# A change to a kernel

A Trainium2 kernel in Tile for eight cores. Each change is traced through the code before it is run; then its result is given, and at the end why.

## The inputs

From the reference program:

~~~python
kernel_name = 'mk_xattn_seq_d1_seqx_r4_661fa9'
~~~

The reference program's inputs, by name, type and shape, before any split over the cores:

~~~text
x: bfloat16 [32, 256, 256]
ctx_768: bfloat16 [32, 256, 192]
L0_xattn_Wq1: bfloat16 [256, 1024]
L0_xattn_Wk1: bfloat16 [256, 1024]
L0_xattn_Wv1: bfloat16 [256, 1024]
L0_xattn_Wo1: bfloat16 [1024, 256]
L0_xattn_bo1: bfloat16 [256]
L0_xattn_Wq2: bfloat16 [256, 1024]
L0_xattn_Wk2: bfloat16 [192, 1024]
L0_xattn_Wv2: bfloat16 [192, 1024]
L0_xattn_Wo2: bfloat16 [1024, 256]
L0_xattn_bo2: bfloat16 [256]
L0_xattn_Wp: bfloat16 [256, 2048]
L0_xattn_bp: bfloat16 [2048]
L0_xattn_W2: bfloat16 [1024, 256]
L0_xattn_b2: bfloat16 [256]
L0_xattn_g1: bfloat16 [256]
L0_xattn_be1: bfloat16 [256]
L0_xattn_g2: bfloat16 [256]
L0_xattn_be2: bfloat16 [256]
L0_xattn_g3: bfloat16 [256]
L0_xattn_be3: bfloat16 [256]
~~~

## The kernel

This version passes the check below.

~~~python
import concourse.bass as bass
from concourse import mybir
from concourse.masks import make_identity
ACT = mybir.ActivationFunctionType
ALU = mybir.AluOpType
F32 = mybir.dt.float32
BF = mybir.dt.bfloat16
NB = 4
H = 16
EPS = 1e-5
P = "L0_xattn_"
GROUPS = ((0, 1, 2), (3, 4, 5), (6, 7))
def input_shard_spec():
    c = ("core_a", "core_b", "hbm")
    return {"x": (c, None, None), "ctx_768": (c, None, None)}
def kernel(tc, ins, outs):
    nc = tc.nc
    out = outs[0]
    pe, act, dve, pool, sp = nc.tensor, nc.scalar, nc.vector, nc.gpsimd, nc.sync
    with (
        tc.block(name="main", schedule_with_timeline_sim=True),
        tc.sbuf_pool(name="const", bufs=1) as cp,
        tc.sbuf_pool(name="work", bufs=2) as wp,
        tc.sbuf_pool(name="att", bufs=2) as ap_,
    ):
        x_sb = cp.tile([128, NB, 2, 256], BF, name="x_sb")
        c_sb = cp.tile([128, NB, 2, 192], BF, name="c_sb")
        def xload(b):
            sp.dma_start(out=x_sb[:, b], in_=ins["x"][b].rearrange("(t p) d -> p t d", p=128))
        def cload(b):
            sp.dma_start(out=c_sb[:, b], in_=ins["ctx_768"][b].rearrange("(t p) d -> p t d", p=128))
        def wload(name, eng, kp=128, split=1):
            w = ins[P + name]
            K, N = w.shape
            t = cp.tile([kp, K // kp, N], BF, name="w_" + name)
            n = N // split
            for s in range(split):
                eng.dma_start(out=t[:, :, s * n:(s + 1) * n],
                              in_=w[:, s * n:(s + 1) * n].rearrange("(k p) n -> p k n", p=kp))
            return t
        def colload(name, n, eng):
            t0 = cp.tile([128, n], BF, name="cb_" + name)
            with nc.allow_non_contiguous_dma(reason="tiny column vectors"):
                eng.dma_start(out=t0[:], in_=ins[P + name][:].rearrange("(k p) -> p k", p=128))
            t = cp.tile([128, n], F32, name="cf_" + name)
            pool.tensor_copy(t[:], t0[:])
            return t
        def rowload(name, eng):
            t = cp.tile([128, 256], BF, name="rb_" + name)
            eng.dma_start(out=t[:], in_=ins[P + name][:].partition_broadcast(128))
            return t
        xload(0)
        g1, be1 = colload("g1", 2, act), colload("be1", 2, act)
        ident = cp.tile([128, 128], BF, name="ident")
        make_identity(nc, ident[:])
        mhalf = cp.tile([128, 2], F32, name="mhalf")
        dve.memset(mhalf[:], -0.5)
        Wq1 = wload("Wq1", act)
        Wk1 = wload("Wk1", sp)
        Wv1 = wload("Wv1", act)
        xload(1)
        cload(0)
        Wk2 = wload("Wk2", sp, 96)
        Wv2 = wload("Wv2", sp, 96)
        Wo1 = wload("Wo1", sp)
        bo1 = rowload("bo1", sp)
        g2, be2 = colload("g2", 2, sp), colload("be2", 2, sp)
        Wq2 = wload("Wq2", sp)
        xload(2)
        cload(1)
        bo2 = rowload("bo2", sp)
        Wo2 = wload("Wo2", sp)
        g3, be3 = colload("g3", 2, sp), colload("be3", 2, sp)
        xload(3)
        cload(2)
        cload(3)
        Wp = wload("Wp", sp)
        W2 = wload("W2", sp)
        bp = colload("bp", 16, sp)
        b2 = rowload("b2", sp)
        evn = [0]
        def evac(o, i):
            evn[0] += 1
            if evn[0] % 2:
                act.copy(o, i)
            else:
                dve.tensor_copy(o, i)
        x1s, x2b = {}, cp.tile([128, NB, 2, 256], F32, name="x2b")
        h3T = cp.tile([128, 2, NB * 256], BF, name="h3T")
        att_in = {}
        with tc.psum_pool(name="ps", bufs=1) as ps:
            def fill(dt=F32):
                return ps.tile([128, 512 if dt == F32 else 1024], dt, name="f", tag="f", bufs=2)
            def layernorm_T(src, g, be, hT, col0):
                mv = wp.tile([128, 2, 2], F32, name="mv", bufs=4)
                for t in range(2):
                    st = wp.tile([128, 6], F32, name="st", bufs=4)
                    dve.bn_stats(st[:], src[:, t])
                    dve.bn_aggr(mv[:, t], st[:])
                ve = wp.tile([128, 2], F32, name="ve", bufs=4)
                rs = wp.tile([128, 2], F32, name="rs", bufs=4)
                pool.tensor_scalar_add(ve[:], mv[:, :, 1], EPS)
                pool.tensor_tensor(rs[:], ve[:], mhalf[:], ALU.pow)
                pt = fill(BF)
                for t in range(2):
                    h = wp.tile([128, 256], BF, name="h", bufs=4)
                    dve.tensor_scalar(h[:], src[:, t], mv[:, t, 0:1], rs[:, t:t + 1], ALU.subtract, ALU.mult)
                    for k in range(2):
                        c0 = k * 256 + t * 128
                        pe.transpose(pt[:, c0:c0 + 128], h[:, k * 128:(k + 1) * 128], ident[:])
                for k in range(2):
                    dve.tensor_scalar(hT[:, k, col0:col0 + 256], pt[:, k * 256:(k + 1) * 256],
                                      g[:, k:k + 1], be[:, k:k + 1], ALU.mult, ALU.add)
            def projT(W, rhs, nk, dst):
                def one(j):
                    pt = fill()
                    for m in range(2):
                        mm = 2 * j + m
                        for k in range(nk):
                            pe.matmul(pt[:, m * 256:(m + 1) * 256], W[:, k, mm * 128:(mm + 1) * 128], rhs[:, k],
                                      start=(k == 0), stop=(k == nk - 1))
                    evac(dst[:, 2 * j:2 * j + 2].rearrange("p a b -> p (a b)"), pt[:])
                return [lambda j=j: one(j) for j in range(4)]
            def projV(W, lhs, nk, dst):
                def one(t, half):
                    pt = fill()
                    for k in range(nk):
                        pe.matmul(pt[:], lhs[:, k, t * 128:(t + 1) * 128], W[:, k, half * 512:(half + 1) * 512],
                                  start=(k == 0), stop=(k == nk - 1))
                    evac(dst[:, t, half * 8:half * 8 + 8, 0:64], pt[:].rearrange("p (h d) -> p h d", d=64))
                return [lambda t=t, half=half: one(t, half) for half in range(2) for t in range(2)]
            def newV(name):
                V = ap_.tile([128, 2, H, 65], BF, name=name)
                pool.memset(V[:, :, :, 64:65], 1.0)
                return V
            def stA(b):
                hT = wp.tile([128, 2, 256], BF, name="hT")
                qT = ap_.tile([128, 8, 256], BF, name="qT")
                kT = ap_.tile([128, 8, 256], BF, name="kT")
                V = newV("V")
                att_in[b, 1] = (qT, kT, V)
                qs, ks, vs = projT(Wq1, hT, 2, qT), projT(Wk1, hT, 2, kT), projV(Wv1, hT, 2, V)
                return [lambda: layernorm_T(x_sb[:, b], g1, be1, hT, 0), qs[0], ks[0], vs[0], vs[1], qs[1], ks[1],
                        qs[2], ks[2], vs[2], vs[3], qs[3], ks[3]]
            def stKV2(b):
                cT = wp.tile([96, 2, 256], BF, name="cT")
                qT = ap_.tile([128, 8, 256], BF, name="qT2")
                kT = ap_.tile([128, 8, 256], BF, name="kT2")
                V = newV("V2")
                att_in[b, 2] = (qT, kT, V)
                def ct():
                    pt = fill(BF)
                    for t in range(2):
                        for k in range(2):
                            c0 = k * 256 + t * 128
                            pe.transpose(pt[0:96, c0:c0 + 128], c_sb[:, b, t, k * 96:(k + 1) * 96], ident[:])
                    dve.tensor_copy(cT[:].rearrange("p a b -> p (a b)"), pt[0:96, 0:512])
                return [ct] + projT(Wk2, cT, 2, kT) + projV(Wv2, cT, 2, V)
            def oproj(oT, Wo, resid, dst):
                pt = fill()
                for qt in range(2):
                    for c in range(8):
                        pe.matmul(pt[:, qt * 256:(qt + 1) * 256], oT[:, c, qt * 128:(qt + 1) * 128], Wo[:, c],
                                  start=(c == 0), stop=(c == 7))
                dve.tensor_tensor(dst.rearrange("p a b -> p (a b)"), pt[:], resid.rearrange("p a b -> p (a b)"), ALU.add)
            def stC(b, oTs):
                def c0():
                    xb = wp.tile([128, 2, 256], F32, name="xb")
                    pool.tensor_tensor(xb[:], x_sb[:, b], bo1[:].unsqueeze(1).broadcast_to([128, 2, 256]), ALU.add)
                    x1 = wp.tile([128, 2, 256], F32, name="x1", bufs=3)
                    x1s[b] = x1
                    oproj(oTs[b, 1], Wo1, xb[:], x1[:])
                h2T = wp.tile([128, 2, 256], BF, name="h2T")
                qT = att_in[b, 2][0]
                return [c0, lambda: layernorm_T(x1s[b][:], g2, be2, h2T, 0)] + projT(Wq2, h2T, 2, qT)
            def stE(b, oTs):
                def e0():
                    x1b = wp.tile([128, 2, 256], F32, name="x1b")
                    pool.tensor_tensor(x1b[:], x1s[b][:], bo2[:].unsqueeze(1).broadcast_to([128, 2, 256]), ALU.add)
                    x2 = wp.tile([128, 2, 256], F32, name="x2")
                    oproj(oTs[b, 2], Wo2, x1b[:], x2[:])
                    layernorm_T(x2[:], g3, be3, h3T, b * 256)
                    pool.tensor_tensor(x2b[:, b], x2[:], b2[:].unsqueeze(1).broadcast_to([128, 2, 256]), ALU.add)
                return [e0]
            def stAtt(b, layer, oTs):
                oT = ap_.tile([128, 8, 256], BF, name="oT")
                oTs[b, layer] = oT
                st = {}
                def unit(grp, gi, p):
                    qT, kT, V = att_in[b, layer]
                    if gi == 0:
                        st["pv"] = [ps.tile([128, 512], F32, name="pv", tag="pv", bufs=2) for _ in range(2)]
                    pv = st["pv"]
                    S = ps.tile([128, 1024], F32, name="s", tag="s", bufs=2)
                    S4 = S[:].rearrange("p (h k q) -> p h k q", h=2, k=2)
                    for kt in range(2):
                        for h in range(2):
                            pe.matmul(S4[:, h, kt], kT[64 * h:64 * h + 64, p, kt * 128:(kt + 1) * 128],
                                      qT[64 * h:64 * h + 64, p], start=True, stop=True)
                    E = ap_.tile([128, 2, 2, 256], BF, name="E", bufs=4)
                    act.activation(E[:].rearrange("p h k q -> p (h k q)"), S[:], ACT.Exp, scale=0.125)
                    for qt in range(2):
                        for h in range(2):
                            c0 = (2 * gi + h) * 65
                            for kt in range(2):
                                pe.matmul(pv[qt][:, c0:c0 + 65], E[:, h, kt, qt * 128:(qt + 1) * 128],
                                          V[:, kt, 2 * p + h], start=(kt == 0), stop=(kt == 1))
                    if gi == len(grp) - 1:
                        n = 2 * len(grp)
                        o = ap_.tile([128, 2, 384], BF, name="o", bufs=3)
                        for qt in range(2):
                            v3 = pv[qt][:, 0:n * 65].rearrange("p (h d) -> p h d", d=65)
                            rc = wp.tile([128, 8], F32, name="rc", bufs=4)
                            dve.reciprocal(rc[:, 0:n], v3[:, :, 64])
                            dve.tensor_tensor(o[:, qt, 0:n * 64].rearrange("p (h d) -> p h d", d=64), v3[:, :, 0:64],
                                              rc[:, 0:n].unsqueeze(2).broadcast_to([128, n, 64]), ALU.mult)
                        pt = fill(BF)
                        for g in range(len(grp)):
                            for qt in range(2):
                                c0 = g * 256 + qt * 128
                                pe.transpose(pt[:, c0:c0 + 128], o[:, qt, g * 128:(g + 1) * 128], ident[:])
                        dve.tensor_copy(oT[:, grp[0]:grp[0] + len(grp)].rearrange("p a b -> p (a b)"), pt[:, 0:n * 128])
                return [lambda grp=grp, gi=gi, p=p: unit(grp, gi, p) for grp in GROUPS for gi, p in enumerate(grp)]
            def weave(units, fills):
                n, done = len(units), 0
                for i, u in enumerate(units):
                    u()
                    want = (len(fills) * (i + 1)) // n
                    for f in fills[done:want]:
                        f()
                    done = want
            oTs = {}
            for f in stA(0):
                f()
            weave(stAtt(0, 1, oTs), stA(1))
            weave(stAtt(1, 1, oTs), stKV2(0) + stC(0, oTs))
            weave(stAtt(0, 2, oTs), stA(2) + stKV2(1)[:1] * 0 + [])
            kv1 = stKV2(1)
            weave(stAtt(2, 1, oTs), stC(1, oTs) + kv1 + stE(0, oTs))
            weave(stAtt(1, 2, oTs), stA(3))
            kv2 = stKV2(2)
            weave(stAtt(3, 1, oTs), stC(2, oTs) + kv2 + stE(1, oTs))
            kv3 = stKV2(3)
            weave(stAtt(2, 2, oTs), stC(3, oTs) + kv3)
            weave(stAtt(3, 2, oTs), stE(2, oTs))
            for f in stE(3, oTs):
                f()
        mine = cp.tile([128, NB, 2, 256], BF, name="mine")
        every = cp.tile([128, 8, NB, 512], BF, name="every")
        with (
            tc.psum_pool(name="ps2", bufs=1, reuse_waits="tile") as ps,
            tc.collective(replica_groups=[list(range(8))], shared_outs=[every[:]], sems=4) as cc,
        ):
            for g in range(2):
                rhs = [h3T[:, k, g * 512:(g + 1) * 512] for k in range(2)]
                fT = ap_.tile([128, 8, 512], BF, name="fT", bufs=1)
                for m in range(8):
                    pg = ps.tile([128, 512], F32, name="pg", bufs=3)
                    pa = ps.tile([128, 512], F32, name="pa", bufs=3)
                    for half, pt in ((1, pg), (0, pa)):
                        mm = m + 8 * half
                        for k in range(2):
                            pe.matmul(pt[:], Wp[:, k, mm * 128:(mm + 1) * 128], rhs[k], start=(k == 0), stop=(k == 1))
                    ge = wp.tile([128, 512], BF, name="ge", bufs=3)
                    act.activation(ge[:], pg[:], ACT.Gelu, bias=bp[:, 8 + m:9 + m])
                    dve.scalar_tensor_tensor(fT[:, m], pa[:], bp[:, m:m + 1], ge[:], ALU.add, ALU.mult)
                for bb in range(2):
                    b = 2 * g + bb
                    pt = ps.tile([128, 512], F32, name="py", bufs=2)
                    for t in range(2):
                        for c in range(8):
                            pe.matmul(pt[:, t * 256:(t + 1) * 256],
                                      fT[:, c, bb * 256 + t * 128:bb * 256 + t * 128 + 128], W2[:, c],
                                      start=(c == 0), stop=(c == 7))
                    dve.tensor_tensor(mine[:, b].rearrange("p a b -> p (a b)"), pt[:],
                                      x2b[:, b].rearrange("p a b -> p (a b)"), ALU.add)
                    cc.remote_dma_broadcast_einops(every[:, :, b], mine[:, b].rearrange("p t d -> p (t d)"),
                                                   remote_sem=cc.sems[b], repeat="R p f -> S p R f")
                    cc.wait_inc(cc.sems[b], 16, acquire=[every[:, :, b]])
                    o4 = out.rearrange("(r b) (t p) d -> b t p r d", b=NB, p=128)
                    e4 = every[:, :, b].rearrange("p r (t d) -> t p r d", t=2)
                    for t in range(2):
                        (sp, act)[t].dma_start(out=o4[b, t], in_=e4[t])
~~~

## The check

Each version is built for the chip and then run in the instruction-level simulator with its race detector on. The run must end, and the outputs must be finite and agree with the reference within bounds. A version can fail by a data race, a semaphore race, a deadlock, NaN or inf, wrong values, a read of memory that it has not written, or a refusal by the build. The simulator fills memory that was never written with NaN and refuses most reads of bytes that still belong to an earlier tile. Tile gives a tile its slot at its first write; tiles of one tag take their slots in the order in which the code first writes them, while other ready work may be reordered; a deadlock over slots is found when the kernel is built.

## Change 1, to the kernel above

~~~diff
--- before.py
+++ after.py
@@ -78,20 +78,20 @@
         W2 = wload("W2", sp)
         bp = colload("bp", 16, sp)
         b2 = rowload("b2", sp)
-        evn = [0]
-        def evac(o, i):
-            evn[0] += 1
-            if evn[0] % 2:
+        x1s = {}
+        xb = cp.tile([128, NB, 2, 256], F32, name="xb")
+        x2b = xb
+        h3T = cp.tile([128, 2, NB * 256], BF, name="h3T")
+        att_in, oTs = {}, {}
+        def evac(o, i, who):
+            if who == "a":
                 act.copy(o, i)
             else:
                 dve.tensor_copy(o, i)
-        x1s, x2b = {}, cp.tile([128, NB, 2, 256], F32, name="x2b")
-        h3T = cp.tile([128, 2, NB * 256], BF, name="h3T")
-        att_in = {}
-        with tc.psum_pool(name="ps", bufs=1) as ps:
+        with tc.psum_pool(name="ps", bufs=1) as ps, tc.manual_schedule(engines={mybir.EngineType.PE}):
             def fill(dt=F32):
                 return ps.tile([128, 512 if dt == F32 else 1024], dt, name="f", tag="f", bufs=2)
-            def layernorm_T(src, g, be, hT, col0):
+            def ln_stats(src):
                 mv = wp.tile([128, 2, 2], F32, name="mv", bufs=4)
                 for t in range(2):
                     st = wp.tile([128, 6], F32, name="st", bufs=4)
@@ -101,151 +101,200 @@
                 rs = wp.tile([128, 2], F32, name="rs", bufs=4)
                 pool.tensor_scalar_add(ve[:], mv[:, :, 1], EPS)
                 pool.tensor_tensor(rs[:], ve[:], mhalf[:], ALU.pow)
+                h = wp.tile([128, 2, 256], BF, name="h", bufs=4)
+                for t in range(2):
+                    dve.tensor_scalar(h[:, t], src[:, t], mv[:, t, 0:1], rs[:, t:t + 1], ALU.subtract, ALU.mult)
+                return h
+            def ln_T(h, g, be, hT, col0):
                 pt = fill(BF)
-                for t in range(2):
-                    h = wp.tile([128, 256], BF, name="h", bufs=4)
-                    dve.tensor_scalar(h[:], src[:, t], mv[:, t, 0:1], rs[:, t:t + 1], ALU.subtract, ALU.mult)
-                    for k in range(2):
+                for k in range(2):
+                    for t in range(2):
                         c0 = k * 256 + t * 128
-                        pe.transpose(pt[:, c0:c0 + 128], h[:, k * 128:(k + 1) * 128], ident[:])
+                        pe.transpose(pt[:, c0:c0 + 128], h[:, t, k * 128:(k + 1) * 128], ident[:])
                 for k in range(2):
                     dve.tensor_scalar(hT[:, k, col0:col0 + 256], pt[:, k * 256:(k + 1) * 256],
                                       g[:, k:k + 1], be[:, k:k + 1], ALU.mult, ALU.add)
-            def projT(W, rhs, nk, dst):
-                def one(j):
+            def projT(W, rhs, dst):
+                def one(j, who):
                     pt = fill()
                     for m in range(2):
                         mm = 2 * j + m
-                        for k in range(nk):
+                        for k in range(2):
                             pe.matmul(pt[:, m * 256:(m + 1) * 256], W[:, k, mm * 128:(mm + 1) * 128], rhs[:, k],
-                                      start=(k == 0), stop=(k == nk - 1))
-                    evac(dst[:, 2 * j:2 * j + 2].rearrange("p a b -> p (a b)"), pt[:])
-                return [lambda j=j: one(j) for j in range(4)]
-            def projV(W, lhs, nk, dst):
-                def one(t, half):
+                                      start=(k == 0), stop=(k == 1))
+                    evac(dst[:, 2 * j:2 * j + 2].rearrange("p a b -> p (a b)"), pt[:], who)
+                return [(0.525, lambda who, j=j: one(j, who)) for j in range(4)]
+            def projV(W, lhs, dst):
+                def one(t, half, who):
                     pt = fill()
-                    for k in range(nk):
+                    for k in range(2):
                         pe.matmul(pt[:], lhs[:, k, t * 128:(t + 1) * 128], W[:, k, half * 512:(half + 1) * 512],
-                                  start=(k == 0), stop=(k == nk - 1))
-                    evac(dst[:, t, half * 8:half * 8 + 8, 0:64], pt[:].rearrange("p (h d) -> p h d", d=64))
-                return [lambda t=t, half=half: one(t, half) for half in range(2) for t in range(2)]
+                                  start=(k == 0), stop=(k == 1))
+                    evac(dst[:, t, half * 8:half * 8 + 8, 0:64], pt[:].rearrange("p (h d) -> p h d", d=64), who)
+                return [(0.525, lambda who, t=t, half=half: one(t, half, who)) for half in range(2) for t in range(2)]
             def newV(name):
                 V = ap_.tile([128, 2, H, 65], BF, name=name)
                 pool.memset(V[:, :, :, 64:65], 1.0)
                 return V
             def stA(b):
+                h = ln_stats(x_sb[:, b])
+                pool.tensor_tensor(xb[:, b, 0], x_sb[:, b, 0], bo1[:], ALU.add)
+                pool.tensor_tensor(xb[:, b, 1], x_sb[:, b, 1], bo1[:], ALU.add)
                 hT = wp.tile([128, 2, 256], BF, name="hT")
                 qT = ap_.tile([128, 8, 256], BF, name="qT")
                 kT = ap_.tile([128, 8, 256], BF, name="kT")
                 V = newV("V")
                 att_in[b, 1] = (qT, kT, V)
-                qs, ks, vs = projT(Wq1, hT, 2, qT), projT(Wk1, hT, 2, kT), projV(Wv1, hT, 2, V)
-                return [lambda: layernorm_T(x_sb[:, b], g1, be1, hT, 0), qs[0], ks[0], vs[0], vs[1], qs[1], ks[1],
-                        qs[2], ks[2], vs[2], vs[3], qs[3], ks[3]]
+                qs, ks, vs = projT(Wq1, hT, qT), projT(Wk1, hT, kT), projV(Wv1, hT, V)
+                return [(0.26, lambda who: ln_T(h, g1, be1, hT, 0))] + qs + ks + vs
             def stKV2(b):
                 cT = wp.tile([96, 2, 256], BF, name="cT")
                 qT = ap_.tile([128, 8, 256], BF, name="qT2")
                 kT = ap_.tile([128, 8, 256], BF, name="kT2")
                 V = newV("V2")
                 att_in[b, 2] = (qT, kT, V)
-                def ct():
+                def ct(who):
                     pt = fill(BF)
                     for t in range(2):
                         for k in range(2):
                             c0 = k * 256 + t * 128
                             pe.transpose(pt[0:96, c0:c0 + 128], c_sb[:, b, t, k * 96:(k + 1) * 96], ident[:])
-                    dve.tensor_copy(cT[:].rearrange("p a b -> p (a b)"), pt[0:96, 0:512])
-                return [ct] + projT(Wk2, cT, 2, kT) + projV(Wv2, cT, 2, V)
-            def oproj(oT, Wo, resid, dst):
+                    evac(cT[:].rearrange("p a b -> p (a b)"), pt[0:96, 0:512], "v")
+                return [(0.26, ct)] + projT(Wk2, cT, kT) + projV(Wv2, cT, V)
+            def oproj(oT, Wo, qt, resid, dst):
                 pt = fill()
-                for qt in range(2):
-                    for c in range(8):
-                        pe.matmul(pt[:, qt * 256:(qt + 1) * 256], oT[:, c, qt * 128:(qt + 1) * 128], Wo[:, c],
-                                  start=(c == 0), stop=(c == 7))
-                dve.tensor_tensor(dst.rearrange("p a b -> p (a b)"), pt[:], resid.rearrange("p a b -> p (a b)"), ALU.add)
-            def stC(b, oTs):
-                def c0():
-                    xb = wp.tile([128, 2, 256], F32, name="xb")
-                    pool.tensor_tensor(xb[:], x_sb[:, b], bo1[:].unsqueeze(1).broadcast_to([128, 2, 256]), ALU.add)
-                    x1 = wp.tile([128, 2, 256], F32, name="x1", bufs=3)
-                    x1s[b] = x1
-                    oproj(oTs[b, 1], Wo1, xb[:], x1[:])
+                for c in range(8):
+                    pe.matmul(pt[:, 0:256], oT[:, c, qt * 128:(qt + 1) * 128], Wo[:, c], start=(c == 0), stop=(c == 7))
+                dve.tensor_tensor(dst[:, qt], pt[:, 0:256], resid[:, qt], ALU.add)
+            def stO1(b):
+                x1 = wp.tile([128, 2, 256], F32, name="x1", bufs=3)
+                hs = {}
+                def o(qt):
+                    oproj(oTs[b, 1], Wo1, qt, xb[:, b], x1)
+                    if qt == 1:
+                        hs["h"] = ln_stats(x1)
+                        x1b = wp.tile([128, 2, 256], F32, name="x1b", bufs=3)
+                        for t in range(2):
+                            pool.tensor_tensor(x1b[:, t], x1[:, t], bo2[:], ALU.add)
+                        x1s[b] = x1b
+                return [(1.05, lambda who: o(0)), (1.05, lambda who: o(1))], hs
+            def stQ2(b, hs):
                 h2T = wp.tile([128, 2, 256], BF, name="h2T")
-                qT = att_in[b, 2][0]
-                return [c0, lambda: layernorm_T(x1s[b][:], g2, be2, h2T, 0)] + projT(Wq2, h2T, 2, qT)
-            def stE(b, oTs):
-                def e0():
-                    x1b = wp.tile([128, 2, 256], F32, name="x1b")
-                    pool.tensor_tensor(x1b[:], x1s[b][:], bo2[:].unsqueeze(1).broadcast_to([128, 2, 256]), ALU.add)
-                    x2 = wp.tile([128, 2, 256], F32, name="x2")
-                    oproj(oTs[b, 2], Wo2, x1b[:], x2[:])
-                    layernorm_T(x2[:], g3, be3, h3T, b * 256)
-                    pool.tensor_tensor(x2b[:, b], x2[:], b2[:].unsqueeze(1).broadcast_to([128, 2, 256]), ALU.add)
-                return [e0]
-            def stAtt(b, layer, oTs):
-                oT = ap_.tile([128, 8, 256], BF, name="oT")
-                oTs[b, layer] = oT
-                st = {}
-                def unit(grp, gi, p):
-                    qT, kT, V = att_in[b, layer]
-                    if gi == 0:
-                        st["pv"] = [ps.tile([128, 512], F32, name="pv", tag="pv", bufs=2) for _ in range(2)]
-                    pv = st["pv"]
-                    S = ps.tile([128, 1024], F32, name="s", tag="s", bufs=2)
-                    S4 = S[:].rearrange("p (h k q) -> p h k q", h=2, k=2)
+                return [(0.26, lambda who: ln_T(hs["h"], g2, be2, h2T, 0))] + projT(Wq2, h2T, att_in[b, 2][0])
+            def stO2(b):
+                x2 = wp.tile([128, 2, 256], F32, name="x2")
+                hs = {}
+                def o(qt):
+                    oproj(oTs[b, 2], Wo2, qt, x1s[b], x2)
+                    if qt == 1:
+                        hs["h"] = ln_stats(x2)
+                        for t in range(2):
+                            pool.tensor_tensor(x2b[:, b, t], x2[:, t], b2[:], ALU.add)
+                return ([(1.05, lambda who: o(0)), (1.05, lambda who: o(1))],
+                        [(0.26, lambda who: ln_T(hs["h"], g3, be3, h3T, b * 256))])
+            def du_S(b, layer, j):
+                qT, kT, V = att_in[b, layer]
+                Es = []
+                Ss = [ps.tile([128, 2, 2, 256], F32, name="s", tag="s", bufs=2) for _ in range(2)]
+                for i, S in enumerate(Ss):
+                    p = 2 * j + i
                     for kt in range(2):
                         for h in range(2):
-                            pe.matmul(S4[:, h, kt], kT[64 * h:64 * h + 64, p, kt * 128:(kt + 1) * 128],
+                            pe.matmul(S[:, h, kt], kT[64 * h:64 * h + 64, p, kt * 128:(kt + 1) * 128],
                                       qT[64 * h:64 * h + 64, p], start=True, stop=True)
+                for S in Ss:
                     E = ap_.tile([128, 2, 2, 256], BF, name="E", bufs=4)
-                    act.activation(E[:].rearrange("p h k q -> p (h k q)"), S[:], ACT.Exp, scale=0.125)
-                    for qt in range(2):
-                        for h in range(2):
-                            c0 = (2 * gi + h) * 65
-                            for kt in range(2):
-                                pe.matmul(pv[qt][:, c0:c0 + 65], E[:, h, kt, qt * 128:(qt + 1) * 128],
-                                          V[:, kt, 2 * p + h], start=(kt == 0), stop=(kt == 1))
-                    if gi == len(grp) - 1:
-                        n = 2 * len(grp)
-                        o = ap_.tile([128, 2, 384], BF, name="o", bufs=3)
-                        for qt in range(2):
-                            v3 = pv[qt][:, 0:n * 65].rearrange("p (h d) -> p h d", d=65)
-                            rc = wp.tile([128, 8], F32, name="rc", bufs=4)
-                            dve.reciprocal(rc[:, 0:n], v3[:, :, 64])
-                            dve.tensor_tensor(o[:, qt, 0:n * 64].rearrange("p (h d) -> p h d", d=64), v3[:, :, 0:64],
-                                              rc[:, 0:n].unsqueeze(2).broadcast_to([128, n, 64]), ALU.mult)
-                        pt = fill(BF)
-                        for g in range(len(grp)):
-                            for qt in range(2):
-                                c0 = g * 256 + qt * 128
-                                pe.transpose(pt[:, c0:c0 + 128], o[:, qt, g * 128:(g + 1) * 128], ident[:])
-                        dve.tensor_copy(oT[:, grp[0]:grp[0] + len(grp)].rearrange("p a b -> p (a b)"), pt[:, 0:n * 128])
-                return [lambda grp=grp, gi=gi, p=p: unit(grp, gi, p) for grp in GROUPS for gi, p in enumerate(grp)]
-            def weave(units, fills):
-                n, done = len(units), 0
-                for i, u in enumerate(units):
-                    u()
-                    want = (len(fills) * (i + 1)) // n
-                    for f in fills[done:want]:
-                        f()
-                    done = want
-            oTs = {}
-            for f in stA(0):
-                f()
-            weave(stAtt(0, 1, oTs), stA(1))
-            weave(stAtt(1, 1, oTs), stKV2(0) + stC(0, oTs))
-            weave(stAtt(0, 2, oTs), stA(2) + stKV2(1)[:1] * 0 + [])
-            kv1 = stKV2(1)
-            weave(stAtt(2, 1, oTs), stC(1, oTs) + kv1 + stE(0, oTs))
-            weave(stAtt(1, 2, oTs), stA(3))
-            kv2 = stKV2(2)
-            weave(stAtt(3, 1, oTs), stC(2, oTs) + kv2 + stE(1, oTs))
+                    act.activation(E[:].rearrange("p h k q -> p (h k q)"), S[:].rearrange("p h k q -> p (h k q)"),
+                                   ACT.Exp, scale=0.125)
+                    Es.append(E)
+                return Es
+            def du_PV(b, layer, p, E):
+                V = att_in[b, layer][2]
+                pv = ps.tile([128, 512], F32, name="pv", tag="pv", bufs=2)
+                for qt in range(2):
+                    for h in range(2):
+                        c0 = (2 * qt + h) * 65
+                        for kt in range(2):
+                            pe.matmul(pv[:, c0:c0 + 65], E[:, h, kt, qt * 128:(qt + 1) * 128], V[:, kt, 2 * p + h],
+                                      start=(kt == 0), stop=(kt == 1))
+                v3 = pv[:, 0:260].rearrange("p (a d) -> p a d", d=65)
+                rc = wp.tile([128, 4], F32, name="rc", bufs=4)
+                dve.reciprocal(rc[:], v3[:, :, 64])
+                o = ap_.tile([128, 2, 128], BF, name="o", bufs=4)
+                dve.tensor_tensor(o[:].rearrange("p q (h d) -> p (q h) d", d=64), v3[:, :, 0:64],
+                                  rc[:].unsqueeze(2).broadcast_to([128, 4, 64]), ALU.mult)
+                return pv, o
+            def du_T(b, layer, p, pv, o):
+                tt = pv[:, 384:512].bitcast(BF)
+                for qt in range(2):
+                    pe.transpose(tt[:, qt * 128:(qt + 1) * 128], o[:, qt], ident[:])
+                dve.tensor_copy(oTs[b, layer][:, p], tt)
+            fillq = []
+            turn = [0]
+            def take(budget, who):
+                i = 0
+                while fillq and budget > 0.2:
+                    c, f = fillq.pop(0)
+                    f(who[min(i, len(who) - 1)])
+                    budget -= c
+                    i += 1
+            pend = {}
+            def finish_T():
+                if "T" in pend:
+                    for args in pend.pop("T"):
+                        du_T(*args)
+            def du(b, layer, j, fills):
+                fillq.extend(fills)
+                per = sum(c for c, _ in fillq)
+                finish_T()
+                Es = du_S(b, layer, j) if b is not None else None
+                prev = pend.pop("E", None)
+                take(per * 0.25, "v")
+                Ts = []
+                if prev:
+                    pb, pl, pj, pE = prev
+                    Ts.append((pb, pl, 2 * pj, *du_PV(pb, pl, 2 * pj, pE[0])))
+                    take(per * 0.25, "v")
+                    Ts.append((pb, pl, 2 * pj + 1, *du_PV(pb, pl, 2 * pj + 1, pE[1])))
+                take(100, "a")
+                if Ts:
+                    pend["T"] = Ts
+                if Es:
+                    pend["E"] = (b, layer, j, Es)
+            def slot(b, layer, *fills):
+                if b is not None:
+                    oTs[b, layer] = ap_.tile([128, 8, 256], BF, name="oT", bufs=3)
+                for j, f in enumerate(fills):
+                    du(b, layer, j, f)
+            for i, (c, f) in enumerate(stA(0)):
+                f("av"[i % 2])
+            a1, kv0 = stA(1), stKV2(0)
+            slot(0, 1, a1[:5], a1[5:9], a1[9:13], kv0[:5])
+            a2 = stA(2)
+            (o, hs), kv1 = stO1(0), stKV2(1)
+            q = stQ2(0, hs)
+            slot(1, 1, kv0[5:9], o, a2[:5], q[:3] + a2[5:7])
+            o, hs = stO1(1)
+            slot(0, 2, q[3:] + a2[7:9], o, a2[9:13], kv1[:5])
+            (p, l), a3 = stO2(0), stA(3)
+            q = stQ2(1, hs)
+            slot(2, 1, kv1[5:9], p, q, a3[:4] + l)
+            (o, hs), kv2 = stO1(2), stKV2(2)
+            slot(1, 2, a3[4:9], o, a3[9:13], kv2[:5])
+            p, l = stO2(1)
+            q = stQ2(2, hs)
             kv3 = stKV2(3)
-            weave(stAtt(2, 2, oTs), stC(3, oTs) + kv3)
-            weave(stAtt(3, 2, oTs), stE(2, oTs))
-            for f in stE(3, oTs):
-                f()
-        mine = cp.tile([128, NB, 2, 256], BF, name="mine")
+            slot(3, 1, kv2[5:9], q, p, kv3[:5] + l)
+            o, hs = stO1(3)
+            q = stQ2(3, hs)
+            slot(2, 2, kv3[5:7], o, kv3[7:9], q[:3])
+            p, l = stO2(2)
+            slot(3, 2, q[3:], p, [], l)
+            slot(None, 0, [], [])
+            p, l = stO2(3)
+            for c, f in p + l:
+                f("v")
+        mine = x_sb
         every = cp.tile([128, 8, NB, 512], BF, name="every")
         with (
             tc.psum_pool(name="ps2", bufs=1, reuse_waits="tile") as ps,
~~~

### Trace

1. Hunks in order.
 - `evac` takes a `who` argument instead of a counter.
 - `xb` moves from "work" to "const" as [128,4,2,256] F32, and `x2b = xb`.
 - PE comes under `tc.manual_schedule`.
 - `layernorm_T` splits into `ln_stats` (tag `h`, now [128,2,256], bufs 4) and `ln_T`.
 - `oproj` works per `qt`. `stC`/`stE` become `stO1`, `stQ2`, `stO2`; `x1b` has bufs 3.
 - Attention becomes `du_S`, `du_PV`, `du_T`: tag `s` takes two tiles per unit, `pv` holds one head pair, and the transposes land in `pv[:, 384:512].bitcast(BF)`. `o` has bufs 4 and `oT` bufs 3.
 - `weave` becomes `slot`/`du`/`take`.
 - `mine = x_sb`.

2. PSUM space: `f` 2 x 1 bank, `s` 2 x 2 banks, `pv` 2 x 1 bank. That is 8 banks of 2 KiB, exactly the 16 KiB per partition the Trainium skill gives. The layout fills it without excess.

3. SBUF in bytes per partition.
 - const: x_sb 4096, c_sb 3072, weights 9 x 4096 + 8192 = 45056, rows 1536, ident 256, xb 8192, h3T 4096, every 32768. Sum 99072.
 - att: four q/k tags 32768, V and V2 16640, oT 12288, E 8192, o 2048, fT 8192. Sum 80128.
 - work: h 4096, hT, cT and h2T 6144, x1 6144, x1b 6144, x2 4096, ge 3072. Sum 29696.
 - Total 208896 plus about 1.2 KB of small tiles. The old sums are 103168 + 78592 + 29696 = 211456 plus the same small tiles. The new version is 2560 bytes smaller and stays below about 208 KiB.

4. Score tile: `S` is [128,2,2,256] F32, so `S[:, h, kt]` puts h in bank h of the tile. Operands at partitions 0 and 64 are different row tiles, and different row tiles of one tiling mode must not write one bank and quadrant together. They write separate banks, with both kt halves of a bank from the same row tile.

5. `pv` indices: `c0 = (2 * qt + h) * 65` gives 0, 65, 130, 195. All 260 columns are written before `v3` is read. Each two-matmul group closes before the next `start` clears the bank's bits, and clearing keeps the data. `o` rearranged `p q (h d) -> p (q h) d` has strides 128 and 64, so (q h) merges and matches a = 2*qt+h. `oT[:, p]` then holds heads 2p and 2p+1, as `Wo[:, c]` expects.

6. Does the transpose into columns 384:512 destroy live sums? It starts at byte 1536, after byte 1040, and 128 F32 words give 256 bf16 columns in aligned pairs. It reads `o`, which DVE makes from `pv`, so the sums have already been read. Output and input are both bf16. Clearing the written bits harms nothing that will still accumulate.

7. Run one `du`. Order: `finish_T`, `du_S` with exps, fills, `du_PV` of the previous pair, fills, second `du_PV`, remaining fills. Both `pv` slots are freed by the `tensor_copy` in `finish_T` before two new ones are written. E: pair j+1 is written while pair j is live, making four slots; pair j+2 comes after pair j's PV. `s`: both earlier tiles have their exps in the preceding `du`. `o` allows four with at most two waiting for transpose plus two new. The loops fit PE's pinned order.

8. Are q, k and V complete before use? `du_S` precedes the fills of its own unit, so the tight cases are slot(0,2) and slot(3,2).
 - slot(0,2): `q[:3]` in slot(1,1) j=3 holds ln, chunks 0-1 and chunks 2-3; `q[3:]` runs at j=0 of slot(0,2) and gives 4-7. j=0 reads 0-1, j=1 reads 2-3, j=2 reads 4-5. `kv0[:5]` and `kv0[5:9]` are earlier still.
 - slot(2,1): a2 finishes with `a2[9:13]` at slot(0,2) j=2. slot(3,1): a3 finishes at slot(1,2) j=2.
 - slot(1,2): q(1) at slot(2,1) j=2 and kv1 at j=0. slot(2,2): q(2) at slot(3,1) j=1 and kv2 at j=0.
 - slot(3,2): `kv3[7:9]` at slot(2,2) j=2, `q[3:]` at its own j=0, same as the first case.
 `take(100, "a")` empties `fillq` each unit, so nothing slips further.

9. Is `oT` complete for the output projection? Pair 3 is scored at j=3, gets PV in the next slot's j=0, and is transposed by `finish_T` at the next j=1. Every `o` or `p` fill sits at j=1 or j=2, after that `finish_T`. For (3,2), `slot(None, 0, [], [])` supplies one `du` for PV and one for the transposes before `p + l`. `hs["h"]` is set by `o(1)` ahead of each `ln_T`.

10. Slot reuse, tag by tag, asking whether the old tile's last reader precedes the new first write.
 - `oT` fourth tile (2,1), written at slot(2,1) j=2: (0,1) was read at slot(1,1) j=1. The last, (3,2): (1,2) was read at slot(3,1) j=2.
 - `qT(2)` at slot(1,1) j=2 against scores ending at slot(0,1) j=3; `qT2(3)` at slot(2,2) j=3 against slot(1,2) j=3; `kT2(3)` at slot(3,1) j=3 against the same. All are in order.
 - `h`: A0, A1, A2, O1(0), O1(1), A3, O2(0) and so on; A3 follows `a1[0]`, O2(0) follows `a2[0]`, O2(1) follows q(1).
 - `x1b(3)` at slot(2,2) j=1 against O2(0) at slot(2,1) j=1. cT, hT, h2T and x2 clear likewise.

11. One exception: `newV` runs `pool.memset` at construction. `stA(2)` comes before slot(1,1), yet V(0) is still read by PV of pair 3 in slot(1,1) j=0. `stKV2(3)` comes before slot(3,1) while V2(1) is read in slot(3,1) j=0. Can this lock? The memset waits for a release that depends on all of V(0)'s accessors. PE work before those readers consists of `du_T`, `du_S(1,1,0)` and `kv0[5:7]`; V2(0)'s ones were set earlier. None needs a Pool instruction later than the V(2) memset: `x1b` comes only at j=1. For V2(3) the fills are `kv2[5:9]`, with the same answer. Even if Pool kept code order, no cycle forms, and Pool is not among the pinned engines.

12. Aliases. `x2b[:, b, t]` is written after `x2`, whereas `xb[:, b]` was last read in O1(b), on which layer 2 depends. Pool's write and DVE's read are tracked on one tile. `mine[:, b]` overwrites `x_sb[:, b]` after its `ln_stats` and `xb` readers; shape and dtype equal the removed tile's. `every` and the semaphores are unchanged.

13. Operand legality: Pool touches SBUF only (`xb`, `x1b`, `x2b`, memsets). `oproj` adds one PSUM and one SBUF input on DVE. bf16 PSUM outputs come from transposes alone. The internals of `manual_schedule` are not printed.

14. Weighing: no data is read before its producer, PSUM fits exactly, and PE's fixed order agrees with the slot order. The riskiest access is the early `pool.memset(V[:, :, :, 64:65], 1.0)` against V(0)'s late readers. It is closed by `take`/`du_PV` in slot(1,1) j=0 needing nothing behind that memset. The forecast is a pass, with some doubt left for the unseen scheduler.

Verdict before the run: it passes the check (chance of passing: 80 in 100).

### Result

The version passed the check.

## Why change 1 passed

A near version read memory that it had not written, or went out of bounds:

~~~text
concourse.bass_interp.WorkerFailure: Worker process crashed during simulation: 1 (exit code 1), 2 (exit code 1), 3 (exit code 1), 4 (exit code 1), 5 (exit code 1), 6 (exit code 1), 7 (exit code 1), 8 (exit code 1)
Worker 1 raised RuntimeError: Attempt to read data for sbuf tensor oT_300 (id: 63) accessed memory that's uninitialized
(The other workers' errors are in this exception's `raised`, and on stderr.)
~~~

From that version to this one:

~~~diff
--- before.py
+++ after.py
@@ -244,6 +244,7 @@
                     for args in pend.pop("T"):
                         du_T(*args)
-            def du(b, layer, j, rest):
-                per = sum(c for c, _ in fillq) / rest
+            def du(b, layer, j, fills):
+                fillq.extend(fills)
+                per = sum(c for c, _ in fillq)
                 finish_T()
                 Es = du_S(b, layer, j) if b is not None else None
@@ -256,46 +257,41 @@
                     take(per * 0.25, "v")
                     Ts.append((pb, pl, 2 * pj + 1, *du_PV(pb, pl, 2 * pj + 1, pE[1])))
-                else:
-                    take(per * 0.25, "v")
-                left = sum(c for c, _ in fillq) - per * (rest - 1)
-                take(left, "a")
+                take(100, "a")
                 if Ts:
                     pend["T"] = Ts
                 if Es:
                     pend["E"] = (b, layer, j, Es)
-            def slot(b, layer, fills, n=4):
-                fillq.extend(fills)
+            def slot(b, layer, *fills):
                 if b is not None:
                     oTs[b, layer] = ap_.tile([128, 8, 256], BF, name="oT", bufs=3)
-                for j in range(n):
-                    du(b, layer, j, n - j)
+                for j, f in enumerate(fills):
+                    du(b, layer, j, f)
             for i, (c, f) in enumerate(stA(0)):
                 f("av"[i % 2])
-            kv0 = stKV2(0)
-            slot(0, 1, stA(1) + kv0[:5])
-            o10, hs0 = stO1(0)
+            a1, kv0 = stA(1), stKV2(0)
+            slot(0, 1, a1[:5], a1[5:9], a1[9:13], kv0[:5])
             a2 = stA(2)
-            slot(1, 1, kv0[5:6] + o10 + kv0[6:] + a2[:5] + stQ2(0, hs0))
-            o11, hs1 = stO1(1)
-            slot(0, 2, a2[5:6] + o11 + a2[6:] + [])
-            q21 = stQ2(1, hs1) if False else None
-            kv1 = stKV2(1)
-            a3 = stA(3)
-            o20, l20 = stO2(0)
-            slot(2, 1, kv1[:1] + o20 + kv1[1:5] + stQ2(1, hs1) + kv1[5:] + l20)
-            o12, hs2 = stO1(2)
-            kv2 = stKV2(2)
-            slot(1, 2, a3[:2] + o12 + a3[2:] + stQ2(2, hs2))
-            o21, l21 = stO2(1)
-            slot(3, 1, kv2[:2] + o21 + kv2[2:] + l21)
-            o13, hs3 = stO1(3)
+            (o, hs), kv1 = stO1(0), stKV2(1)
+            q = stQ2(0, hs)
+            slot(1, 1, kv0[5:9], o, a2[:5], q[:3] + a2[5:7])
+            o, hs = stO1(1)
+            slot(0, 2, q[3:] + a2[7:9], o, a2[9:13], kv1[:5])
+            (p, l), a3 = stO2(0), stA(3)
+            q = stQ2(1, hs)
+            slot(2, 1, kv1[5:9], p, q, a3[:4] + l)
+            (o, hs), kv2 = stO1(2), stKV2(2)
+            slot(1, 2, a3[4:9], o, a3[9:13], kv2[:5])
+            p, l = stO2(1)
+            q = stQ2(2, hs)
             kv3 = stKV2(3)
-            slot(2, 2, kv3[:2] + o13 + kv3[2:] + stQ2(3, hs3))
-            o22, l22 = stO2(2)
-            slot(3, 2, [(0.0, lambda who: None)] + o22 + l22)
-            slot(None, 0, [], 2)
-            finish_T()
-            o23, l23 = stO2(3)
-            for c, f in o23 + l23:
+            slot(3, 1, kv2[5:9], q, p, kv3[:5] + l)
+            o, hs = stO1(3)
+            q = stQ2(3, hs)
+            slot(2, 2, kv3[5:7], o, kv3[7:9], q[:3])
+            p, l = stO2(2)
+            slot(3, 2, q[3:], p, [], l)
+            slot(None, 0, [], [])
+            p, l = stO2(3)
+            for c, f in p + l:
                 f("v")
         mine = x_sb
~~~

The only reader of `oT` is the output projection, which reads all eight of its columns. Columns 6 and 7 of one slot are filled late. Pair j=3 gets its `du_PV` in the next slot's j=0, and its transposes run in `finish_T` at that slot's j=1. Here `slot(1, 1, kv0[5:9], o, ...)` pins `o` to j=1. `du` calls `finish_T()` before any `take`, and `take(100, "a")` empties the queue in each unit, so nothing drifts across.

The near version placed the same fills by budget. Its slot(1,1) queue costs 8.92, so `per` is 2.23 and a quarter is 0.5575. At j=0 the first `take` pops `kv0[5]` (0.525). The second pops `o(0)`, before `du_PV` of column 7 and before the transposes of columns 6 and 7. The read precedes its writers in code, so no dependency makes it wait for them. That fits the message, "oT_300 ... uninitialized". The message does not give the batch; (0,1) is likely.

The deciding rule comes from the code's own order plus the message: a reader written ahead of the first writer of its bytes finds never-written bytes, or bytes that still belong to an earlier tile.

On a chip. No chip run of this version is shown, and a pass in the simulator leaves that open.

The trace in hindsight. The forecast was right. Step 9 decided it: it placed every `o` or `p` fill at j=1 or j=2, after the `finish_T` that completes columns 6 and 7, and found the extra `slot(None, 0, [], [])` that does so for (3,2). Step 8 did the same for q, k and V. Recounted: 8 PSUM banks, 208896 against 211456 bytes, the slot reuse of `oT`, `h` and `x1b`, and the column sums. The pass settles the doubts over the early `newV` memset in step 11 and over space. Step 13 noted that the internals of `manual_schedule` are not printed, and PE's fixed order in steps 7 and 14 rests on them; step 14 named that memset as riskiest, while the near run points to step 9's order.

To carry over. When filler work is interleaved with a software-pipelined producer, run the first units of the next slot by hand and check that each consumer is issued after the delayed last pair's write, especially if a cost budget rather than a fixed unit decides its place.
